# A change to a kernel

A Trainium2 kernel in raw Bass. Each change is traced through the code before it is run; then its result is given, and at the end why.

## The inputs

From the reference program:

~~~python
kernel_name = 'mk_gnn_resnorm_d2_gnn_r8_c6bc2f'
~~~

The reference program's inputs, by name, type and shape:

~~~text
x: float32 [6250, 128]
src: int32 [100000]
dst: int32 [100000]
edge_attr_32: float32 [100000, 32]
edge_weight1: float32 [100000, 1]
node_vec1: float32 [6250, 1]
L0_gnn_W: float32 [128, 128]
L0_gnn_b: float32 [128]
L1_gnn_w_src: float32 [128, 128]
L1_gnn_b_src: float32 [128]
L1_gnn_w_dst: float32 [128, 128]
L1_gnn_fc_w1: float32 [32, 64]
L1_gnn_fc_b1: float32 [64]
L1_gnn_fc_w2: float32 [64, 64]
L1_gnn_fc_b2: float32 [64]
L1_gnn_fc_w3: float32 [64, 128]
L1_gnn_fc_b3: float32 [128]
L1_gnn_w_sep: float32 [128, 256]
L1_gnn_b_sep: float32 [256]
L1_gnn_alpha_dot: float32 [1, 8, 16]
L1_gnn_w_proj: float32 [128, 128]
L1_gnn_b_proj: float32 [128]
~~~

## The kernel

This version passes the check below. Parts that the changes do not touch are left out, as marked.

~~~python
import numpy as np
from contextlib import ExitStack
N_NODES, N_EDGES, C = 6250, 100000, 128
P = 128
NB = (N_NODES + P - 1) // P
NP = NB * P
GE = 512
TPG = GE // P
NG = (N_EDGES + GE - 1) // GE
EP = NG * GE
NT = EP // P
NSB, GPS = 14, 14
# ... lines 13 to 15 left out
WIN = 64
HOLD, LAG = 16, 17
NW = NP + WIN
# ... lines 19 to 24 stand in the diff
DEG_STEPS = NT // DEG_T
HALF = NP // (NG // 2)
DP = NP * 8 // P
BIG = 1.0e30
LN_EPS = 1e-5
assert NSB * GPS == NG and NCH * CB == NB and DEG_STEPS * DEG_T == NT and HALF * (NG // 2) == NP and C % HALF == 0
assert (WB_ACT + WB_DVE + WB_POOL) * WB == NG and DP * P == NP * 8
def build(nc, a, out):
    import concourse.bass as bass
    from concourse import mybir
    f32, bf16, i32 = mybir.dt.float32, mybir.dt.bfloat16, mybir.dt.int32
    ALU, ACT, AX = mybir.AluOpType, mybir.ActivationFunctionType, mybir.AxisListType
    ds = bass.ds
# ... lines 38 to 43 stand in the diff
    sem = lambda name: top.enter_context(nc.semaphore(name))
    with top:
        acc = sbuf("acc", [P, 2, NW], f32)
        g_nodes = acc[:, 1, 0:NP].rearrange("p (b c) -> p b c", c=C)
        x1_nodes = sbuf("x1_nodes", [P, NB, C], f32)
        hold = sbuf("hold", [P, HOLD, GE], f32)
        gcn_acc = hold[:].rearrange("p a b -> p (a b)")[:, 0:NW]
        ratio8 = hold[:].rearrange("p a b -> p (a b)")
        src_i = sbuf("src_i", [P, NT + TPG], i32)
        dst_rel = sbuf("dst_rel", [P, NT + 2 * TPG], f32)
        win_i = sbuf("win_i", [P, NG + 2], i32)
        win_f = sbuf("win_f", [P, NG + 2], f32)
        last_f = sbuf("last_f", [P, NG], f32)
        win_iota = sbuf("win_iota", [P, NG + 2], f32)
        iota_i = sbuf("iota_i", [P, P], i32)
        iota_f = sbuf("iota_f", [P, P], f32)
# ... lines 60 to 65 left out
        slot_prev = sbuf("slot_prev", [P, 2, NG], f32)
        max_first = sbuf("max_first", [GPS * H, NSB], f32)
        max_last = sbuf("max_last", [GPS * H, NSB], f32)
        idx = sbuf("idx", [P, 4 * TPG], i32)
        gath = sbuf("gath", [P, 4, TPG, C], f32)
        onehot = sbuf("onehot", [P, 2, TPG, WIN], f32)
        mrad = sbuf("mrad", [P, 2, GE], f32)
        w_gcn = sbuf("w_gcn", [P, C], f32)
        w_sd = sbuf("w_sd", [P, 2 * C], f32)
        w1_bd = sbuf("w1_bd", [P, 2, P], f32)
        w2_bd = sbuf("w2_bd", [P, P], f32)
        w3_2 = sbuf("w3_2", [P, C], f32)
# ... lines 78 to 80 left out
        w_proj = sbuf("w_proj", [P, C], f32)
        b_gcn, b_src, b_proj = (sbuf(n, [P, C], f32) for n in ("b_gcn", "b_src", "b_proj"))
        b1_2, b2_2, b3, b_alpha, b_alpha_half, b_value = (sbuf(n, [P, 1], f32) for n in (
            "b1_2", "b2_2", "b3", "b_alpha", "b_alpha_half", "b_value"))
        neg_edge = sbuf("neg_edge", [GPS * H, GE + 1], f32)
        h_to_hv = sbuf("h_to_hv", [H, P], f32)
        bv_to_hv = sbuf("bv_to_hv", [H, P], f32)
        hv_to_h = sbuf("hv_to_h", [P, H], f32)
# ... lines 89 to 94 stand in the diff
            lo_b = sbuf("lo_b", [P, NT], bf16, st)
            iota_rep = sbuf("iota_rep", [P, P, DEG_T], bf16, st)
            hi_b = sbuf("hi_b", [P, NT], bf16, st)
            last_i = sbuf("last_i", [P, NG], i32, st)
            lo_hot = sbuf("lo_hot", [P, 2, P, DEG_T], bf16, st)
            hi_hot = sbuf("hi_hot", [P, 2, NB, DEG_T], bf16, st)
            xT = sbuf("xT", [P, CC], f32, st)
            attr = sbuf("attr", [P, 2, P], f32, st)
            ea_row = sbuf("ea_row", [P, 2, GE], f32, st)
            h1 = sbuf("h1", [P, 2 * P], f32, st)
            h2 = sbuf("h2", [P, 2 * P], f32, st)
        with ExitStack() as st:
            stage = sbuf("stage", [P, CC], f32, st)
# ... lines 108 to 110 left out
            std, rstd, shift = (sbuf(n, [P, CB], f32, st) for n in ("std", "rstd", "shift"))
            with ExitStack() as st3:
                xc = sbuf("xc", [P, CB, C], f32, st3)
                x1T = sbuf("x1T", [P, CC], f32, st3)
                ms_out = sbuf("ms_out", [P, 2, CB, C], f32, st3)
                md_rest = sbuf("md_rest", [P, CB, C], f32, st3)
                md_parts = sbuf("md_parts", [P, 2, CB, 3, C], bf16, st3)
            with ExitStack() as st5:
                scaled = sbuf("scaled", [P, CC], f32, st5)
                out_c = sbuf("out_c", [P, 2, CB, C], f32, st5)
                expand = sbuf("expand", [GPS * H, GPS, P], f32, st5)
                mrg = [sbuf(f"merge_{n}", [P, NG], f32, st5) for n in range(12)]
# ... lines 123 to 128 stand in the diff
            md_lz = sbuf("md_lz", [P, 2, C], bf16, st)
            hotT = sbuf("hotT", [P, 2, GE], bf16, st)
            msg = sbuf("msg", [P, 2, GE], f32, st)
            pre = sbuf("pre", [P, 2, GE], f32, st)
            tanh = sbuf("tanh", [P, 2, GE], f32, st)
            act_a = sbuf("act_a", [P, 2, GE], f32, st)
            wval = sbuf("wval", [P, 2, GE], f32, st)
            wts = sbuf("wts", [P, 2, TPG, H], f32, st)
            scores = sbuf("scores", [P, TPG, GPS * H], f32, st)
            seg_row = sbuf("seg_row", [GPS * H, GE], i32, st)
            fwd = sbuf("fwd", [GPS * H, GE], f32, st)
            seg_max = sbuf("seg_max", [GPS * H, GE], f32, st)
# ... lines 141 to 143 left out
        ps = top.enter_context(nc.psum_tensor("psum", [P, 8, 512], f32))
        psflat = ps[:].rearrange("p b n -> p (b n)")
        s_in = sem("s_inputs_loaded")
        s_const = sem("s_pool_constants")
        s_prep = sem("s_vector_prepared")
        s_xT = sem("s_xT_loaded")
        s_xw = sem("s_xw_product")
        s_xw_copied = sem("s_xw_copied")
        s_hot = sem("s_degree_onehots")
        s_in0, s_w0 = sem("s_dst_loaded"), sem("s_w_gcn_loaded")
        s_deg = sem("s_degree_products")
        s_sqrt, s_dis, s_g = sem("s_degree_sqrt"), sem("s_dis"), sem("s_g")
        s_gtab = sem("s_g_table_stored")
        s_idx = sem("s_indices_copied")
        s_g1 = [sem(f"s_pass1_rows_{j}") for j in range(4)]
        s_in1, s_ea = ([sem(f"s_{n}_{j}") for j in range(2)] for n in ("features_loaded", "edge_weights_loaded"))
        s_st1 = [sem(f"s_radial_stored_{j}") for j in range(2)]
        s_hot1, s_sum1, s_acc1 = sem("s_onehot1"), sem("s_sum1"), sem("s_acc1")
        s_l1, s_a1, s_l2, s_a2, s_l3, s_rad = (sem(n) for n in (
            "s_mlp1", "s_silu1", "s_mlp2", "s_silu2", "s_mlp3", "s_radial"))
        s_stage, s_t1, s_xin, s_x1, s_t2, s_x1T, s_mm, s_mso, s_mdo, s_mdp, s_x1c = (sem(n) for n in (
            "s_staged", "s_sums_turned", "s_x_chunk", "s_x1_chunk", "s_x1_turned", "s_x1T",
            "s_tables_product", "s_ms_ready", "s_md_ready", "s_md_parts", "s_x1_kept"))
        s_mst, s_mdt, s_padded = sem("s_ms_table_stored"), sem("s_md_table_stored"), sem("s_md_table_padded")
        s_zero = sem("s_acc_zeroed")
        s_ln1, s_ln2 = sem("s_ln_variance"), sem("s_ln_sqrt")
        s_g2 = [sem(f"s_pass2_rows_{j}") for j in range(2)]
        s_dst2, s_md2, s_rad2 = ([sem(f"s_{n}_loaded_{j}") for j in range(2)] for n in ("dst_row", "md_rows", "radial"))
        s_hotT, s_x, s_m, s_sepa, s_sepv, s_pre, s_held, s_u, s_sc = (sem(n) for n in (
            "s_hotT", "s_msg_sum", "s_msg", "s_alpha", "s_value", "s_pre", "s_held", "s_act", "s_scores"))
        s_v, s_agg, s_accd = sem("s_weighted"), sem("s_aggregated"), sem("s_accumulated")
        s_seg, s_sccopy, s_turn, s_shift, s_exp, s_back, s_p = (sem(n) for n in (
            "s_segment_rows", "s_scores_copied", "s_scores_turned", "s_shifted", "s_exp", "s_p_turned", "s_p"))
        s_mx, s_mxe, s_me, s_tot, s_wb = (sem(n) for n in (
# ... lines 178 to 183 stand in the diff
            "s_norm_steps", "s_ln_scales", "s_y_summed", "s_md_high_part", "s_md_middle_part", "s_md_rest", "s_weights_packed",
            "s_weights_inverted", "s_weights_unpacked", "s_weights_spread", "s_scaled", "s_totals_ready"))
        s_v_own, s_a_own, s_p_own = sem("s_vector_own"), sem("s_scalar_own"), sem("s_pool_own")
# ... lines 187 to 189 left out
        loads = [
            (src_i[:], a["srcE"]),
            (win_i[:], a["first"].partition_broadcast(P)), (last_i[:], a["last"].partition_broadcast(P)),
            (w_sd[:, 0:C], a["w_src"]), (w_sd[:, C:2 * C], a["w_dst"]),
# ... lines 194 to 206 left out
        def node_rows(tab, c):
            return tab[0:NP, :].rearrange("(b p) c -> p b c", p=P)[:, ds(c * CB, CB), :]
        def wait_past(eng, sem_, n):
            if not (isinstance(n, int) and n <= 0):
                eng.wait_ge(sem_, n)
        def write_back(eng, copy, first, end):
            with eng.Fori(first, end) as i:
# ... lines 214 to 219 stand in the diff
                    for j in range(2):
                        step(b, pair * 2 + j, pair, j, *parts)
            for k in range(4):
                step(0, k, k // 2, k % 2, True, k >= 1, k >= 2, False, None)
            pairs(0, 2, PPS, True, True, True, False, None)
            for k in range(6):
                step(1, k, k // 2, k % 2, True, True, True, k >= LAG - GPS, k if k < 4 else None)
            pairs(1, 3, PPS, True, True, True, True, None)
            with eng.Fori(2, NSB) as b:
# ... lines 229 to 236 left out
        def _(sp):
# ... lines 238 to 240 left out
            for dst, src in loads:
                sp.dma_start(dst, src).then_inc(s_in, 16)
            sp.wait_ge(s_const, 1)
            for dst, src in placed:
                sp.dma_start(dst, src).then_inc(s_in, 16)
# ... lines 246 to 249 left out
            sp.dma_start(g_tab.rearrange("(b p) c -> p b c", p=P), g_nodes).then_inc(s_gtab, 16)
            def load_attr(g, j):
                sp.dma_start(attr[:, j, :], a["attrT"][:, ds(g * P, P)]).then_inc(s_in1[j], 16)
            def load_ea(g, j):
                sp.dma_start(ea_row[:, j, :], a["ea_row"][:, ds(g * GE, GE)].partition_broadcast(P)).then_inc(s_ea[j], 16)
# ... lines 255 to 268 left out
            sp.dma_start(md_tab[NP:NW], zeros[:]).then_inc(s_padded, 16)
            def tables(c):
                sp.wait_ge(s_mso, c + 1)
                sp.sem_inc(s_store_seen, 1)
                wait_past(sp, s_mst, c * 16)
                sp.dma_start(node_rows(ms_tab, c), ms_out[:, ds(c % 2, 1)].rearrange("p o b c -> p (o b) c")).then_inc(s_mst, 16)
                sp.wait_ge(s_mdp, c + 1)
                sp.sem_inc(s_store_seen, 1)
                wait_past(sp, s_mdt, c * 16)
                sp.dma_start(md_tab[0:NP].rearrange("(b p) n c -> p b (n c)", p=P)[:, ds(c * CB, CB), :],
                             md_parts[:, ds(c % 2, 1)].rearrange("p o b n c -> p (o b) (n c)")).then_inc(s_mdt, 16)
            tables(0)
            with sp.Fori(1, NCH) as c:
                tables(c)
            sp.wait_ge(s_mst, 16 * NCH)
            sp.wait_ge(s_mdt, 16 * NCH)
# ... lines 285 to 290 stand in the diff
                w = sp.value_load(win_i[0:1, ds(g, 1)], min_val=0, max_val=NP - 1)
                sp.dma_start(md_hm[:, j, :], md_tab[ds(w, WIN), 0:2, :].rearrange("r n c -> n r c")).then_inc(s_md2[j], 16)
                sp.dma_start(md_lz[0:WIN, j, :], md_tab[ds(w, WIN), 2, :]).then_inc(s_md2[j], 16)
            def load_rad(g, j):
                sp.dma_start(mrad[:, j, :], rad_tab[ds(g, 1), :, :]).then_inc(s_rad2[j], 16)
            def next_loads(g, j):
                sp.wait_ge(s_hotT, g + 1)
                load_dst(g + 2, j)
                sp.wait_ge(s_x, g + 1)
# ... lines 300 to 302 left out
            def seg_load(b):
                rows = a["dst_row"][:, ds(b * (GPS * GE), GPS * GE)].rearrange("o (g e) -> g o e", g=GPS)
                sp.dma_start(seg_row[:], rows.broadcast_to([GPS, H, GE])).then_inc(s_seg, 16)
# ... lines 306 to 313 left out
            with sp.Fori(1, NSB - 1) as b:
# ... lines 315 to 319 left out
                with sp.Fori(2, PPS) as k:
                    for j in range(2):
                        next_loads(b * GPS + k * 2 + j, j)
            with sp.Fori(0, 2) as k:
# ... lines 324 to 327 left out
            with sp.Fori(2, PPS - 1) as k:
                for j in range(2):
                    next_loads(k * 2 + (j + (NSB - 1) * GPS), j)
# ... lines 331 to 336 stand in the diff
            sp.wait_ge(s_inv, 1)
            sp.dma_start(packed(acc[0:H, 1, 0:NP]), den_p[:, 1, :]).then_inc(s_unpacked, 16)
            sp.dma_start(packed(ratio8[0:H, 0:NP]), den_p[:, 2, :]).then_inc(s_unpacked, 16)
            def result(c):
                sp.wait_ge(s_y, c + 1)
                sp.sem_inc(s_store_seen, 1)
# ... lines 343 to 345 left out
            with sp.Fori(1, NCH) as c:
                result(c)
            sp.wait_ge(s_out, 16 * NCH)
        @block.gpsimd
        def _(pool):
# ... lines 351 to 361 left out
            nc.gpsimd.affine_select(out=hv_to_h[:], in_=hv_to_h[:], compare_op=ALU.not_equal, fill=1.0, base=0,
                                    pattern=[[-K, H]], channel_multiplier=1)
# ... lines 364 to 370 stand in the diff
                def arrived(i, m):
                    return i * (16 * TPG * 4 // R) + 16 * TPG * (m // R + 1)
                def step(i, first):
                    for n in range(4):
                        m = (n + 1) % 4
                        if not first or n == 3:
                            pool.wait_ge(sems[m % R], arrived(i if n == 3 else i - 1, m))
                            pool.sem_inc(s_slot, 1)
                        copy_list(i * 4 + (n + 1), m)
                        pool.wait_ge(s_idx, i * 4 + (n + 1 + copies_before))
                        pool.sem_inc(s_slot, 1)
# ... lines 382 to 391 stand in the diff
                    step(i, False)
# ... lines 393 to 398 stand in the diff
                nc.gpsimd.tensor_copy(x1_nodes[:, ds(c * CB, CB), :], xc[:]).then_inc(s_x1c, 1)
            def last_part(c):
                pool.wait_ge(s_mid, c + 1)
                pool.sem_inc(s_slot, 1)
                parts = lambda n: md_parts[:, ds(c % 2, 1), :, n].rearrange("p o b c -> p (o b) c")
                nc.gpsimd.tensor_tensor(md_rest[:], md_rest[:], parts(1), ALU.subtract).then_inc(s_part, 1)
                pool.wait_ge(s_part, c + 1)
                pool.sem_inc(s_slot, 1)
                nc.gpsimd.tensor_copy(parts(2), md_rest[:]).then_inc(s_mdp, 1)
            keep(0)
            with pool.Fori(1, NCH) as c:
                keep(c)
# ... lines 411 to 420 stand in the diff
            nc.gpsimd.affine_select(out=expand[:].rearrange("p g (h v) -> p g h v", h=H), in_=expand[:].rearrange("p g (h v) -> p g h v", h=H),
                                    compare_op=ALU.not_equal, fill=1.0, base=0,
# ... lines 423 to 425 left out
            nc.gpsimd.tensor_copy(marks[:, 2:3], marks[:, 3:4]).then_inc(s_wb, 1)
        @block.tensor
        def _(pe):
            mm = nc.tensor.matmul
# ... lines 430 to 462 left out
            def group1(i, n, first):
# ... lines 464 to 474 left out
                mm(ps[:, 2, 0:2 * P], w2_bd[:], h1[:], start=True, stop=True).then_inc(s_l2, 1)
                pe.wait_ge(s_hot1, g + 1)
                pe.wait_ge(s_g1[n], i * (16 * TPG) + 16 * TPG)
                if not start:
                    pe.wait_ge(s_acc1, g)
                for t in range(TPG):
                    last = mm(ps[:, 0, 0:WIN], gath[:, n, t, :], onehot[:, j, t, :], start=t == 0, stop=t == TPG - 1)
                last.then_inc(s_sum1, 1)
            for n in range(4):
                group1(0, n, True)
            with pe.Fori(1, NG // 4) as i:
# ... lines 486 to 491 stand in the diff
                for i in range(CB):
                    last = nc.tensor.transpose(psflat[:, i * P:i * P + P], stage[:, i * P:i * P + P], ident[:])
# ... lines 494 to 511 left out
            def x_of(g, q, j):
                pe.wait_ge(s_g2[j], q * (16 * TPG) + 16 * TPG)
# ... lines 514 to 519 left out
                last.then_inc(s_x, 1)
            def sep_of(g, j):
                pe.wait_ge(s_m, g + 1)
                wait_past(pe, s_pre, g)
                mm(ps[:, 2, :], w_alpha[:], msg[:, j, :], start=True, stop=True).then_inc(s_sepa, 1)
# ... lines 525 to 534 left out
            def agg_of(g, j):
                pe.wait_ge(s_v, g + 1)
                wait_past(pe, s_accd, g)
# ... lines 538 to 542 left out
                last.then_inc(s_agg, 1)
            def step4(b, k, pair, j, x, sep, sc, val, sm):
# ... lines 545 to 553 left out
                if val:
                    agg_of(g - LAG, 1 - j)
                if sm == 1:
                    pe.wait_ge(s_sccopy, b)
                    for t in range(TPG):
                        last = nc.tensor.transpose(ps[0:GPS * H, 6, t * P:t * P + P], scores[:, t, :], ident[:])
                    last.then_inc(s_turn, 1)
                if sm == 2:
                    pe.wait_ge(s_exp, b)
                    for t in range(TPG):
                        last = nc.tensor.transpose(ps[:, 6, t * GPS * H:(t + 1) * GPS * H], p_row[:, t * P:t * P + P], ident[0:GPS * H, 0:GPS * H])
# ... lines 565 to 576 stand in the diff
            pe.wait_ge(s_totals, 1)
            mm(ps[0:H, 3, 0:NG], hv_to_h[:], totals[:, 1, :], start=True, stop=True).then_inc(s_mx, 1)
            def spread(c):
                wait_past(pe, s_o, c)
                for n, (mat, src) in enumerate(((h_to_hv, acc[0:H, 1, :]), (bv_to_hv, ratio8[0:H, :]))):
                    for o in range(0, CC, 512):
                        w = min(512, CC - o)
                        last = mm(psflat[:, 1024 * n + o:1024 * n + o + w], mat[:], src[:, ds(c * CC + o, w)], start=True, stop=True)
                last.then_inc(s_spread, 1)
            def project(c):
                pe.wait_ge(s_o, c + 1)
                wait_past(pe, s_ysum, c + NCH)
# ... lines 589 to 600 left out
        def _(act):
# ... lines 602 to 606 left out
            af(dis[:], ps[:, 7, 0:NB], ACT.Sqrt, bias=1.0).then_inc(s_sqrt, 1)
            def group1(q, j, first):
# ... lines 609 to 612 left out
                af(h1[:], ps[:, 1, 0:2 * P], ACT.Silu, bias=b1_2[:]).then_inc(s_a1, 1)
# ... lines 614 to 616 left out
                af(h2[:], ps[:, 2, 0:2 * P], ACT.Silu, bias=b2_2[:]).then_inc(s_a2, 1)
            for j in range(2):
                group1(0, j, True)
            with act.Fori(1, NG // 2) as q:
                for j in range(2):
                    group1(q, j, False)
            def normalise(n, dst, sem_):
                act.wait_ge(s_ln1, n + 1)
                nc.scalar.sqrt(std[:], rstd[:]).then_inc(s_ln2, 1)
                act.wait_ge(s_ln3, n + 1)
# ... lines 627 to 633 stand in the diff
            def norm3b(c):
                wait_past(act, s_x1c, c)
                wait_past(act, s_t2, c)
# ... lines 637 to 641 left out
            def tables_parts(c, early):
                parts = lambda n: md_parts[:, ds(c % 2, 1), :, n].rearrange("p o b c -> p (o b) c")
                act.wait_ge(s_mm, c + 1)
                if not early:
                    act.wait_ge(s_mdt, (c - 1) * 16)
                nc.scalar.copy(parts(0), psflat[:, 3072:3072 + CC].rearrange("p (b c) -> p b c", c=C)).then_inc(s_hi, 1)
# ... lines 648 to 656 left out
            for c in (1, 2):
                chunk3(c, True)
            with act.Fori(3, NCH) as c:
# ... lines 660 to 666 stand in the diff
                sums = ps[:, 5, 0:2 * WIN].rearrange("p (a w) -> p a w", a=2)
                nc.scalar.copy(slot_prev[:, :, ds(g, 1)], acc[:, :, ds(w, 1)])
                nc.scalar.copy(slot_first[:, :, ds(g, 1)], sums[:, :, 0:1])
                nc.scalar.copy(acc[:, :, ds(w + 1, WIN - 1)], sums[:, :, 1:WIN]).then_inc(s_accd, 1)
            def step4(b, k, pair, j, x, sep, sc, val, sm):
                g = b * GPS + k
                if sep:
                    act.wait_ge(s_sepa, g)
                    wait_past(act, s_u, g - 2)
                    af(pre[:, 1 - j, :], ps[:, 2, :], ACT.Identity, bias=b_alpha[:])
                    af(tanh[:, 1 - j, :], ps[:, 2, :], ACT.Tanh, bias=b_alpha_half[:], scale=0.5).then_inc(s_pre, 1)
                    act.wait_ge(s_sepv, g)
                    if val:
                        act.wait_ge(s_v, g - (LAG - 1))
                    nc.scalar.copy(hold[:, ds((g - 1) % HOLD, 1), :], ps[:, 3, :]).then_inc(s_held, 1)
                if sm == 2:
# ... lines 683 to 690 stand in the diff
                act.wait_ge(s_mxe, n + 1)
                af(mrg[9 + n][:], mrg[9 + n][:], ACT.Exp).then_inc(s_me, 1)
            act.wait_ge(s_tot, 1)
            write_back(act, nc.scalar.copy, 0, WB_ACT)
            nc.scalar.copy(marks[:, 0:1], marks[:, 3:4]).then_inc(s_wb, 1)
            def norm5(c, early):
                if not early:
                    act.wait_ge(s_out, (c - 1) * 16)
                normalise(c + NCH, lambda i: out_c[:, ds(c % 2, 1), i, :], s_y)
            for c in range(2):
                norm5(c, True)
            with act.Fori(2, NCH) as c:
                norm5(c, False)
        @block.vector
        def _(dve):
            V = nc.vector
            tt, ts, stt = V.tensor_tensor, V.tensor_scalar, V.scalar_tensor_tensor
            own = [0]
            def chain(ins):
                own[0] += 1
                ins.then_inc(s_v_own, 1)
                dve.wait_ge(s_v_own, own[0])
# ... lines 713 to 720 left out
            def hots(s, j, first):
# ... lines 722 to 725 left out
                tt(hi_hot[:, j], iota_rep[:, 0:NB], tiles(hi_b, NB), ALU.is_equal).then_inc(s_hot, 1)
# ... lines 727 to 733 left out
            dve.wait_ge(s_xw_copied, NCH)
            tt(g_nodes, g_nodes, dis[:].unsqueeze(2).broadcast_to([P, NB, C]), ALU.mult).then_inc(s_g, 1)
            dve.wait_ge(s_in, N_IN)
            V.tensor_copy(part_f[:], part_i[:])
            V.tensor_copy(win_f[:], win_i[:])
            V.tensor_copy(last_f[:], last_i[:])
            V.memset(dst_rel[:, NT:], 0.0)
            V.tensor_copy(dst_rel[:, 0:NT], dst_i[:])
            ts(b_alpha_half[:], b_alpha[:], 0.5, None, ALU.mult)
            ts(a_dot[:], a_dot[:], 0.4, None, ALU.mult)
            tt(bv_to_hv[:], bv_to_hv[:], h_to_hv[:], ALU.mult)
            chain(V.memset(neg_edge[:], -BIG))
            chain(ts(part_w[0:WIN, :], part_f[0:WIN, :], 0.0, None, ALU.add))
            chain(ts(part_w[WIN:P, :], part_f[WIN:P, :], float(WIN), None, ALU.subtract))
# ... lines 748 to 754 stand in the diff
            def radial(g, q, j):
                dve.wait_ge(s_l3, g + 1)
                dve.wait_ge(s_ea[j], q * 16 + 16)
                wait_past(dve, s_st1[j], q * 16)
                halves = lambda z: z.rearrange("p (r e) -> p r e", r=2)
                stt(halves(mrad[:, j, :]), ps[:, 3:5, 0:2 * P], b3[:], halves(ea_row[:, j, :]), ALU.add, ALU.mult).then_inc(s_rad, 1)
            def group1(q, j, first):
# ... lines 762 to 764 left out
                w = dve.value_load(win_i[0:1, ds(g, 1)], min_val=0, max_val=NP - 1)
                wait_past(dve, s_acc1, g)
                prepare(q, j)
                dve.wait_ge(s_sum1, g + 1)
                window = gcn_acc[:, ds(w, WIN)]
                tt(window, window, ps[:, 0, 0:WIN], ALU.add).then_inc(s_acc1, 1)
# ... lines 771 to 775 left out
            def prepare(q, j):
                cols = lambda z, n: z[:, ds(n * HALF, HALF)]
                x1_flat = x1_nodes[:].rearrange("p b c -> p (b c)")
                if j == 0:
                    bias = b_gcn[:, ds(q % (C // HALF) * HALF, HALF)]
                    tt(cols(x1_flat, q), cols(x1_flat, q), bias, ALU.add)
                    if not (isinstance(q, int) and q == 0):
                        clear(q - 1)
                else:
                    stt(cols(x1_flat, q), cols(acc[:, 1, :], q), dis[:, ds(q // (C // HALF), 1)], cols(x1_flat, q), ALU.mult, ALU.add)
# ... lines 786 to 789 left out
            with dve.Fori(2, NG // 2) as q:
                for j in range(2):
                    group1(q, j, False)
# ... lines 793 to 798 stand in the diff
                    last = V.bn_stats(bn[:, i, :], y[:, i, :])
                last.then_inc(s_norm, 1)
                dve.wait_ge(s_norm, n * 4 + 2)
                dve.sem_inc(s_stats_seen, 1)
# ... lines 803 to 806 left out
                ts(rstd[:], mean_var[:, :, 1], LN_EPS, None, ALU.add).then_inc(s_ln1, 1)
# ... lines 808 to 812 left out
            def norm3(c):
# ... lines 814 to 820 left out
                V.tensor_copy(marks[:, 1:2], marks[:, 3:4]).then_inc(s_ysum, 1)
                statistics(c)
                scales(c)
            def tables3(c, early):
# ... lines 825 to 827 left out
                tt(ms_out[:, ds(c % 2, 1)].rearrange("p o b c -> p (o b) c"), psflat[:, 2048:2048 + CC].rearrange("p (b c) -> p b c", c=C),
                   b_src[:].unsqueeze(1).broadcast_to([P, CB, C]), ALU.add).then_inc(s_mso, 1)
                dve.wait_ge(s_hi, c + 1)
                wait_past(dve, s_mdp, c)
                tt(md_rest[:], psflat[:, 3072:3072 + CC].rearrange("p (b c) -> p b c", c=C),
                   md_parts[:, ds(c % 2, 1), :, 0].rearrange("p o b c -> p (o b) c"), ALU.subtract).then_inc(s_mdr, 1)
# ... lines 834 to 837 left out
            with dve.Fori(3, NCH) as c:
                norm3(c)
                tables3(c - 1, False)
            tables3(NCH - 1, False)
            dve.wait_ge(s_mso, NCH)
            dve.wait_ge(s_mdr, NCH)
# ... lines 844 to 856 stand in the diff
                tt(wval[:, j, :].rearrange("p (t h v) -> p t h v", t=TPG, h=H),
                   hold[:, ds(g % HOLD, 1), :].rearrange("p o (t h v) -> p (o t) h v", t=TPG, h=H), weights, ALU.mult).then_inc(s_v, 1)
            def maxima_of(b):
                dve.wait_ge(s_seg, b * 16 + 16)
                inner = neg_edge[:, 1:GE]
                tt(inner, seg_row[:, 1:GE], seg_row[:, 0:GE - 1], ALU.not_equal).then_inc(s_sm, 1)
                dve.wait_ge(s_sm, b * 4 + 1)
                ts(inner, inner, -BIG, None, ALU.mult).then_inc(s_sm, 1)
                dve.wait_ge(s_sm, b * 4 + 2)
                dve.wait_ge(s_turn, b + 1)
                turned = ps[0:GPS * H, 6, :]
                V.tensor_tensor_scan(fwd[:], neg_edge[:, 0:GE], turned, -BIG, ALU.add, ALU.max).then_inc(s_sm, 1)
                dve.wait_ge(s_sm, b * 4 + 3)
                V.tensor_tensor_scan(seg_max[:, ::-1], neg_edge[:, GE:0:-1], fwd[:, ::-1], -BIG, ALU.add, ALU.max).then_inc(s_sm, 1)
                dve.wait_ge(s_sm, b * 4 + 4)
                tt(shifted[:], turned, seg_max[:], ALU.subtract).then_inc(s_shift, 1)
                V.tensor_copy(max_first[:, ds(b, 1)], seg_max[:, 0:1])
                V.tensor_copy(max_last[:, ds(b, 1)], seg_max[:, GE - 1:GE]).then_inc(s_maxes, 1)
            def step4(b, k, pair, j, x, sep, sc, val, sm):
# ... lines 876 to 878 left out
                if sm == 3:
                    dve.wait_ge(s_back, b)
                    V.tensor_copy(p_edge[:].rearrange("p t g h -> p (t g h)"), ps[:, 6, 0:TPG * GPS * H]).then_inc(s_p, 1)
# ... lines 882 to 884 left out
                if x:
                    dve.wait_ge(s_x, g + 1)
                    dve.wait_ge(s_rad2[j], (b * PPS + pair) * 16 + 16)
                    tt(msg[:, j, :], ps[:, j, :], mrad[:, j, :], ALU.mult).then_inc(s_m, 1)
                    hotT_next(b, k, pair, j)
                if sep:
                    dve.wait_ge(s_pre, g)
                    wait_past(dve, s_sc, g - 2)
                    stt(act_a[:, 1 - j, :], tanh[:, 1 - j, :], 1.5, pre[:, 1 - j, :], ALU.add, ALU.mult).then_inc(s_u, 1)
                if sm == 1:
                    dve.wait_ge(s_sc, b * GPS)
                    V.tensor_copy(scores[:].rearrange("p t (g h) -> p g t h", g=GPS),
                                  ps[:, 4, 0:GPS * TPG * H].rearrange("p (g t h) -> p g t h", g=GPS, t=TPG)).then_inc(s_sccopy, 1)
            def hotT_next(b, k, pair, j):
                hotT_of(b * GPS + (k + 2), b * PPS + (pair + 1), j)
            for j in range(2):
                hotT_of(j, 0, j)
# ... lines 902 to 907 stand in the diff
            V.memset(cont, 0.0)
            V.memset(chained, 0.0)
            V.memset(m_lt, -BIG)
            V.memset(e_last, 0.0)
            chain(V.memset(e_chain, 0.0))
            V.tensor_copy(slot_first[:, 1, :], ps[:, 2, 0:NG])
            V.tensor_copy(slot_prev[:, 1, :], ps[:, 2, NG:2 * NG])
            V.tensor_copy(m_f.rearrange("p (b g) -> p g b", g=GPS), ps[:, 0, 0:NG].rearrange("p (g b) -> p g b", b=NSB))
            V.tensor_copy(m_l.rearrange("p (b g) -> p g b", g=GPS), ps[:, 1, 0:NG].rearrange("p (g b) -> p g b", b=NSB))
            tt(single, win_f[:, 0:NG], last_f[:], ALU.is_equal)
            chain(tt(cont[:, n1], win_f[:, n1], last_f[:, n0], ALU.is_equal))
            chain(tt(chained[:, n1], cont[:, n1], single[:, n0], ALU.mult))
# ... lines 920 to 926 left out
            tt(e_first, m_f, m_tot, ALU.subtract).then_inc(s_mxe, 1)
            chain(tt(e_last[:, n1], m_l[:, n0], m_tot[:, n1], ALU.subtract))
            ts(e_last, e_last, 0.0, None, ALU.min).then_inc(s_mxe, 1)
            chain(tt(e_chain[:, n1], m_tot[:, n0], m_tot[:, n1], ALU.subtract))
            ts(e_chain, e_chain, 0.0, None, ALU.min).then_inc(s_mxe, 1)
# ... lines 932 to 947 left out
            V.tensor_copy(totals[0:H, 1, :], ps[0:H, 3, 0:NG]).then_inc(s_tot, 1)
            dve.wait_ge(s_tot, 1)
            write_back(dve, V.tensor_copy, WB_ACT, WB_ACT + WB_DVE)
            V.tensor_copy(marks[:, 1:2], marks[:, 3:4]).then_inc(s_wb, 1)
# ... lines 952 to 954 left out
            tt(den_p[:, 2, :], den_p[:, 0, :], den_p[:, 1, :], ALU.mult).then_inc(s_inv, 1)
            def weigh5(c):
                dve.wait_ge(s_spread, c + 1)
                tt(scaled[:], psflat[:, 0:CC], acc[:, 0, ds(c * CC, CC)], ALU.mult).then_inc(s_scaled, 1)
            def add5(c):
                wait_past(dve, s_pr, c)
                dve.wait_ge(s_scaled, c + 1)
                tt(stage[:], psflat[:, 1024:1024 + CC], scaled[:], ALU.add).then_inc(s_o, 1)
            def norm5(c):
                dve.wait_ge(s_pr, c + 1)
                wait_past(dve, s_y, c)
                tt(y[:], psflat[:, 2048:2048 + CC].rearrange("p (b c) -> p b c", c=C), x1_nodes[:, ds(c * CB, CB), :], ALU.add).then_inc(s_norm, 1)
                dve.wait_ge(s_norm, c * 4 + (NCH * 4 + 1))
                V.tensor_copy(marks[:, 1:2], marks[:, 3:4]).then_inc(s_ysum, 1)
# ... lines 969 to 978 left out
def kernel(**inputs):
# ... lines 980 to 984 left out
    row = lambda x: np.ascontiguousarray(x.reshape(1, -1))
    pad = EP - N_EDGES
    src = np.concatenate([v["src"].astype(np.int32), np.zeros(pad, np.int32)])
    dst = np.concatenate([v["dst"].astype(np.int32), np.full(pad, NP - 1, np.int32)])
# ... lines 989 to 1015 left out
~~~

## The check

Each version is built for the chip and then run in the instruction-level simulator with its race detector on. The run must end, and the outputs must be finite and agree with the reference within bounds. A version can fail by a data race, a semaphore race, a deadlock, NaN or inf, wrong values, a read of memory that it has not written, or a refusal by the build. The simulator fills memory that was never written with NaN and refuses most reads of bytes that still belong to an earlier tile.

## Change 1, to the kernel above

~~~diff
--- before.py
+++ after.py
@@ -19,6 +19,7 @@
 CB = 7
 NCH = NB // CB
 CC = CB * P
+assert NW % WIN == 0
 H, K = 8, 16
 RAD, FC = 32, 64
 DEG_T = 14
@@ -38,6 +39,9 @@
     g_tab = nc.dram_tensor("g_tab", [NP, C], f32, kind="Internal").ap()
     ms_tab = nc.dram_tensor("ms_tab", [NP, C], f32, kind="Internal").ap()
     md_tab = nc.dram_tensor("md_tab", [NW, 3, C], bf16, kind="Internal").ap()
+    edge_rows = nc.dram_tensor("edge_rows", [EP, C], f32, kind="Internal").ap()
+    spill_wval = nc.dram_tensor("spill_wval", [NG, P, GE], f32, kind="Internal").ap()
+    spill_wts = nc.dram_tensor("spill_wts", [NG, P, TPG * H], f32, kind="Internal").ap()
     rad_tab = nc.dram_tensor("rad_tab", [NG, P, GE], f32, kind="Internal").ap()
     top = ExitStack()
     sbuf = lambda name, shape, dt, st=top: st.enter_context(nc.sbuf_tensor(name, shape, dt))
@@ -89,6 +93,11 @@
         ones_row = sbuf("ones_row", [1, P], f32)
         marks = sbuf("marks", [P, 4], f32)
         zeros = sbuf("zeros", [WIN, 3, C], bf16)
+        extra_i = sbuf("extra_i", [P, 3], i32)
+        ahead = sbuf("ahead", [P, 1], f32)
+        at_f, gap = sbuf("at_f", [P, 1], f32), sbuf("gap", [P, 1], f32)
+        at_i = sbuf("at_i", [P, 1], i32)
+        rel_w = sbuf("rel_w", [P, TPG], f32)
         with ExitStack() as st:
             dst_i = sbuf("dst_i", [P, NT], i32, st)
             lo_i, hi_i = (sbuf(n, [P, NT], i32, st) for n in ("lo_i", "hi_i"))
@@ -123,6 +132,11 @@
                 mrg2 = sbuf("mrg2", [P, 2, NG], f32, st5)
                 totals = sbuf("totals", [P, 2, NG], f32, st5)
                 den_p = sbuf("den_p", [P, 3, DP], f32, st5)
+        with ExitStack() as st:
+            far_f = sbuf("far_f", [P, 1], f32, st)
+            far_i = sbuf("far_i", [P, 1], i32, st)
+            far_md = sbuf("far_md", [P, 3, C], bf16, st)
+            far_row = sbuf("far_row", [P, C], f32, st)
         with ExitStack() as st:
             dst_row = sbuf("dst_row", [P, 2, GE], i32, st)
             md_hm = sbuf("md_hm", [P, 2, C], bf16, st)
@@ -178,6 +192,11 @@
             "s_max_product", "s_merge_shift", "s_merge_exp", "s_totals", "s_written_back"))
         s_o, s_pr, s_y, s_out = sem("s_o"), sem("s_projected"), sem("s_y_ready"), sem("s_out_stored")
         s_sm, s_maxes = sem("s_softmax_steps"), sem("s_group_maxima")
+        s_sum1_done, s_rows_ready, s_far_zero, s_fixed = (sem(n) for n in ("s_pass1_complete", "s_rows_ready", "s_md_table_cleared", "s_sums_complete"))
+        s_w1_free, s_w1_hot, s_w1_sum, s_w1_own, s_w1_rows, s_w1_idx = (sem(f"s_wide1_{n}") for n in ("free", "onehot", "sum", "own", "rows", "idx"))
+        s_far_own, s_far_dst, s_far_idx, s_far_rows, s_far_sum, s_far_st = (sem(f"s_far_{n}") for n in ("own", "dst", "idx", "rows", "sum", "stored"))
+        s_w2_free, s_w2_hot, s_w2_sum, s_w2_own, s_w2_rows, s_spill = (sem(f"s_wide2_{n}") for n in ("free", "onehot", "sum", "own", "rows", "spilled"))
+        s_spill_seen = sem("s_spill_seen")
         s_stats_seen, s_store_seen = sem("s_stats_seen"), sem("s_store_seen")
         s_slot, s_part = sem("s_slot_seen_free"), sem("s_part_steps")
         s_norm, s_ln3, s_ysum, s_hi, s_mid, s_mdr, s_packed, s_inv, s_unpacked, s_spread, s_scaled, s_totals = (sem(n) for n in (
@@ -214,6 +233,17 @@
                 at = [eng.value_load(win_i[0:1, ds(i * WB + n, 1)], min_val=0, max_val=NP - 1) for n in range(WB)]
                 for n in range(WB):
                     copy(acc[:, :, ds(at[n], 1)], totals[:, :, ds(i * WB + n, 1)])
+        def extra_windows(eng):
+            return eng.value_load(extra_i[0:1, 0:1], min_val=0, max_val=NP // WIN)
+        def any_wide(eng):
+            return eng.value_load(extra_i[0:1, 1:2], min_val=0, max_val=1)
+        def visits(eng, body, extra, after=None):
+            with eng.If(extra > 0):
+                with eng.Fori(0, extra) as k:
+                    with eng.Fori(0, NG) as g:
+                        body(k * NG + g, k, g)
+                    if after:
+                        after(k)
         def all_steps4(eng, step):
             def pairs(b, first, end, *parts):
                 with eng.Fori(first, end) as pair:
@@ -285,6 +315,18 @@
             sp.wait_ge(s_padded, 16)
             for j in range(2):
                 sp.wait_ge(s_st1[j], 16 * (NG // 2))
+            extra, wide = extra_windows(sp), any_wide(sp)
+            sp.sem_inc(s_far_st, 16)
+            with sp.If(wide > 0):
+                with sp.Fori(0, NT) as t:
+                    sp.wait_ge(s_far_sum, t + 1)
+                    sp.sem_inc(s_store_seen, 1)
+                    sp.dma_start(edge_rows[ds(t * P, P), :], far_row[:]).then_inc(s_far_st, 16)
+                sp.wait_ge(s_far_st, 16 * NT + 16)
+                with sp.Fori(0, NW // WIN) as n:
+                    sp.dma_start(md_tab[ds(n * WIN, WIN)], zeros[:]).then_inc(s_far_zero, 16)
+                sp.wait_ge(s_far_zero, 16 * (NW // WIN))
+            sp.sem_inc(s_rows_ready, 1)
             def load_dst(g, j):
                 sp.dma_start(dst_row[:, j, :], a["dst_row"][:, ds(g * GE, GE)].partition_broadcast(P)).then_inc(s_dst2[j], 16)
             def load_md(g, j):
@@ -331,6 +373,12 @@
             for j in range(2):
                 sp.wait_ge(s_hotT, NG - 1 + j)
                 load_dst(NG + j, j)
+            def load_spilled(n, k, g):
+                sp.wait_ge(s_w2_free, n + 1)
+                sp.sem_inc(s_store_seen, 1)
+                sp.dma_start(gath[:, 0].rearrange("p t c -> p (t c)"), spill_wval[ds(g, 1), :, :]).then_inc(s_w2_rows, 16)
+                sp.dma_start(gath[:, 1, 0, 0:TPG * H], spill_wts[ds(g, 1), :, :]).then_inc(s_w2_rows, 16)
+            visits(sp, load_spilled, extra)
             packed = lambda ap: ap.rearrange("h (i n) -> h i n", n=DP)
             sp.wait_ge(s_wb, 3)
             sp.dma_start(den_p[:, 0, :], packed(acc[0:H, 1, 0:NP])).then_inc(s_packed, 16)
@@ -364,7 +412,7 @@
             nc.gpsimd.memset(zeros[:], 0.0)
             nc.gpsimd.iota(iota_i[:], pattern=[[1, P]], base=0, channel_multiplier=0)
             nc.gpsimd.iota(part_i[:], pattern=[[0, 1]], base=0, channel_multiplier=1).then_inc(s_const, 1)
-            def gathers(tab, sems, used, copies_before):
+            def gathers(tab, sems, used, copies_before, narrow=None, wide=None):
                 R = len(sems)
                 def copy_list(g, n):
                     nc.gpsimd.tensor_copy(idx[:, n * TPG:(n + 1) * TPG], src_i[:, ds(g * TPG, TPG)]).then_inc(s_idx, 1)
@@ -382,10 +430,19 @@
                         if not (first and n < R):
                             pool.wait_ge(used, i * 4 + (n + 1 - R))
                             pool.sem_inc(s_slot, 1)
-                        for t in range(TPG):
-                            pool.indirect_dma_start(gath[:, n % R, t, :], None, tab,
-                                                    bass.IndirectOffsetOnAxis(idx[:, n * TPG + t:n * TPG + t + 1], 0)
-                                                    ).then_inc(sems[n % R], 16)
+                        def gather():
+                            for t in range(TPG):
+                                pool.indirect_dma_start(gath[:, n % R, t, :], None, tab,
+                                                        bass.IndirectOffsetOnAxis(idx[:, n * TPG + t:n * TPG + t + 1], 0)
+                                                        ).then_inc(sems[n % R], 16)
+                        if wide is None:
+                            gather()
+                            continue
+                        with pool.If(narrow > 0):
+                            gather()
+                        with pool.If(wide > 0):
+                            for t in range(TPG):
+                                pool.dma_start(gath[:, n % R, t, :], edge_rows[ds((i * 4 + n) * GE + t * P, P), :]).then_inc(sems[n % R], 16)
                 copy_list(0, 0)
                 step(0, True)
                 with pool.Fori(1, NG // 4) as i:
@@ -393,6 +450,21 @@
             pool.wait_ge(s_in, N_IN)
             pool.wait_ge(s_gtab, 16)
             gathers(g_tab, s_g1, s_sum1, 0)
+            for j in range(4):
+                pool.wait_ge(s_g1[j], 4 * TPG * NG)
+            pool.wait_ge(s_idx, NG + 1)
+            pool.wait_ge(s_prep, 1)
+            extra, wide = extra_windows(pool), any_wide(pool)
+            def gather_again(n, k, g):
+                pool.wait_ge(s_w1_free, n + 1)
+                pool.sem_inc(s_slot, 1)
+                nc.gpsimd.tensor_copy(idx[:, 0:TPG], src_i[:, ds(g * TPG, TPG)]).then_inc(s_w1_idx, 1)
+                pool.wait_ge(s_w1_idx, n + 1)
+                pool.sem_inc(s_slot, 1)
+                for t in range(TPG):
+                    pool.indirect_dma_start(gath[:, 0, t, :], None, g_tab, bass.IndirectOffsetOnAxis(idx[:, t:t + 1], 0)
+                                            ).then_inc(s_w1_rows, 16)
+            visits(pool, gather_again, extra)
             def keep(c):
                 pool.wait_ge(s_x1, c + 1)
                 pool.sem_inc(s_slot, 1)
@@ -411,10 +483,21 @@
                 last_part(c - 1)
             last_part(NCH - 1)
             pool.wait_ge(s_mst, 16 * NCH)
-            for j in range(4):
-                pool.wait_ge(s_g1[j], 4 * TPG * NG)
-            pool.wait_ge(s_idx, NG + 1)
-            gathers(ms_tab, s_g2, s_x, NG + 1)
+            pool.wait_ge(s_mdt, 16 * NCH)
+            pool.wait_ge(s_padded, 16)
+            with pool.If(wide > 0):
+                with pool.Fori(0, NT) as t:
+                    pool.wait_ge(s_far_dst, t + 1)
+                    pool.sem_inc(s_slot, 1)
+                    nc.gpsimd.tensor_copy(idx[:, 0:1], src_i[:, ds(t, 1)])
+                    nc.gpsimd.tensor_copy(idx[:, 1:2], far_i[:]).then_inc(s_far_idx, 1)
+                    pool.wait_ge(s_far_idx, t + 1)
+                    pool.sem_inc(s_slot, 1)
+                    for row, tab, n in ((gath[:, 0, 0, :], ms_tab, 0), (far_md[:].rearrange("p n c -> p (n c)"), md_tab.rearrange("r n c -> r (n c)"), 1)):
+                        pool.indirect_dma_start(row, None, tab, bass.IndirectOffsetOnAxis(idx[:, n:n + 1], 0)).then_inc(s_far_rows, 16)
+            pool.wait_ge(s_rows_ready, 1)
+            narrow = pool.value_load(extra_i[0:1, 2:3], min_val=0, max_val=1)
+            gathers(ms_tab, s_g2, s_x, NG + 1, narrow, wide)
             pool.wait_ge(s_accd, NG)
             nc.gpsimd.memset(expand[:], 0.0).then_inc(s_p_own, 1)
             pool.wait_ge(s_p_own, 2)
@@ -486,6 +569,15 @@
                 for n in range(4):
                     group1(i, n, False)
             l3(NG - 1)
+            pe.wait_ge(s_prep, 1)
+            extra = extra_windows(pe)
+            def sums_again(n, k, g):
+                pe.wait_ge(s_w1_rows, n * (16 * TPG) + 16 * TPG)
+                pe.wait_ge(s_w1_hot, n + 1)
+                for t in range(TPG):
+                    last = mm(ps[:, 0, 0:WIN], gath[:, 0, t, :], onehot[:, 0, t, :], start=t == 0, stop=t == TPG - 1)
+                last.then_inc(s_w1_sum, 1)
+            visits(pe, sums_again, extra)
             def turn_sums(c):
                 pe.wait_ge(s_stage, c + 1)
                 wait_past(pe, s_ysum, c)
@@ -565,12 +657,21 @@
                     last.then_inc(s_back, 1)
             pe.wait_ge(s_zero, 1)
             all_steps4(pe, step4)
+            def weighted_again(n, k, g):
+                pe.wait_ge(s_w2_rows, n * 32 + 32)
+                pe.wait_ge(s_w2_hot, n + 1)
+                for t in range(TPG):
+                    mm(ps[:, 5, 0:WIN], gath[:, 0, t, :], onehot[:, 0, t, :], start=t == 0, stop=t == TPG - 1)
+                for t in range(TPG):
+                    last = mm(ps[0:H, 5, WIN:2 * WIN], gath[:, 1, 0, t * H:t * H + H], onehot[:, 0, t, :], start=t == 0, stop=t == TPG - 1)
+                last.then_inc(s_w2_sum, 1)
+            visits(pe, weighted_again, extra)
             pe.wait_ge(s_const, 2)
             for n, src in enumerate((max_first, max_last)):
                 for g in range(GPS):
                     last = mm(ps[:, n, g * NSB:(g + 1) * NSB], expand[:, g, :], src[:], start=True, stop=True)
             last.then_inc(s_mx, 1)
-            pe.wait_ge(s_accd, NG)
+            pe.wait_ge(s_fixed, 1)
             for n, src in enumerate((slot_first, slot_prev)):
                 last = mm(ps[:, 2, n * NG:(n + 1) * NG], h_to_hv[:], src[0:H, 1, :], start=True, stop=True)
             last.then_inc(s_mx, 1)
@@ -627,7 +728,7 @@
                 for i in range(CB):
                     last = af(dst(i), y[:, i, :], ACT.Identity, bias=shift[:, i:i + 1], scale=rstd[:, i:i + 1])
                 last.then_inc(sem_, 1)
-            act.wait_ge(s_acc1, NG)
+            act.wait_ge(s_sum1_done, 1)
             def norm3(c):
                 wait_past(act, s_t1, c)
                 nc.scalar.copy(stage[:], gcn_acc[:, ds(c * CC, CC)]).then_inc(s_stage, 1)
@@ -660,7 +761,15 @@
                 chunk3(c, False)
             tables_x1T(NCH - 1)
             tables_parts(NCH - 1, False)
-            def accumulate(g):
+            act.wait_ge(s_prep, 1)
+            wide = any_wide(act)
+            def accumulate(g, j):
+                with act.If(wide > 0):
+                    act.wait_ge(s_v, g + 1)
+                    act.dma_start(spill_wval[ds(g, 1), :, :], wval[:, j, :]).then_inc(s_spill, 16)
+                    act.dma_start(spill_wts[ds(g, 1), :, :], wts[:, j].rearrange("p t h -> p (t h)")).then_inc(s_spill, 16)
+                    act.wait_ge(s_spill, g * 32 + 32)
+                    act.sem_inc(s_spill_seen, 1)
                 w = act.value_load(win_i[0:1, ds(g, 1)], min_val=0, max_val=NP - 1)
                 act.wait_ge(s_agg, g + 1)
                 wait_past(act, s_accd, g)
@@ -683,8 +792,7 @@
                     act.wait_ge(s_shift, b)
                     af(p_row[:], shifted[:], ACT.Exp).then_inc(s_exp, 1)
                 if val:
-                    accumulate(g - LAG)
-            act.wait_ge(s_prep, 1)
+                    accumulate(g - LAG, 1 - j)
             act.wait_ge(s_zero, 1)
             all_steps4(act, step4)
             for n in range(3):
@@ -748,7 +856,41 @@
             ts(win_iota[:], win_f[:], part_w[:], None, ALU.add)
             chain(tt(dst_rel[:, 0:NT].rearrange("p (g t) -> p g t", t=TPG), dst_rel[:, 0:NT].rearrange("p (g t) -> p g t", t=TPG),
                      win_f[:, 0:NG].unsqueeze(2).broadcast_to([P, NG, TPG]), ALU.subtract))
+            chain(tt(last_f[:], last_f[:], win_f[:, 0:NG], ALU.subtract))
+            chain(V.tensor_reduce(at_f[:], last_f[:], AX.X, ALU.max))
+            chain(V.tensor_copy(at_i[:], at_f[:]))
+            chain(ts(extra_i[:, 0:1], at_i[:], WIN.bit_length() - 1, None, ALU.arith_shift_right))
+            chain(ts(extra_i[:, 1:2], extra_i[:, 0:1], 1, None, ALU.min))
+            chain(ts(extra_i[:, 2:3], extra_i[:, 1:2], 0, None, ALU.is_equal))
+            chain(V.tensor_copy(last_f[:], last_i[:]))
             V.memset(gcn_acc, 0.0).then_inc(s_prep, 1)
+            dve.wait_ge(s_prep, 1)
+            extra, wide = extra_windows(dve), any_wide(dve)
+            def further_windows(free, hot, summed, steps, add):
+                V.memset(ahead[:], float(WIN)).then_inc(steps, 1)
+                V.tensor_copy(marks[:, 1:2], marks[:, 3:4]).then_inc(free, 1)
+                def visit(n, k, g):
+                    done = n * 3 + k
+                    dve.wait_ge(free, n + 1)
+                    dve.sem_inc(s_stats_seen, 1)
+                    dve.wait_ge(steps, done + 1)
+                    dve.sem_inc(s_stats_seen, 1)
+                    ts(at_f[:], win_f[:, ds(g, 1)], ahead[:], float(NP), ALU.add, ALU.min).then_inc(steps, 1)
+                    dve.wait_ge(steps, done + 2)
+                    dve.sem_inc(s_stats_seen, 1)
+                    V.tensor_copy(at_i[:], at_f[:])
+                    tt(gap[:], win_f[:, ds(g, 1)], at_f[:], ALU.subtract).then_inc(steps, 1)
+                    dve.wait_ge(steps, done + 3)
+                    dve.sem_inc(s_stats_seen, 1)
+                    ts(rel_w[:], dst_rel[:, ds(g * TPG, TPG)], gap[:], None, ALU.add).then_inc(steps, 1)
+                    dve.wait_ge(steps, done + 4)
+                    dve.sem_inc(s_stats_seen, 1)
+                    tt(onehot[:, 0], iota_f[:, 0:WIN].unsqueeze(1).broadcast_to([P, TPG, WIN]),
+                       rel_w[:].unsqueeze(2).broadcast_to([P, TPG, WIN]), ALU.is_equal).then_inc(hot, 1)
+                    w = dve.value_load(at_i[0:1, 0:1], min_val=0, max_val=NP)
+                    dve.wait_ge(summed, n + 1)
+                    add(w).then_inc(free, 1)
+                visits(dve, visit, extra, lambda k: ts(ahead[:], ahead[:], float(WIN), None, ALU.add).then_inc(steps, 1))
             def make_onehot(g, j):
                 return tt(onehot[:, j], iota_f[:, 0:WIN].unsqueeze(1).broadcast_to([P, TPG, WIN]),
                           dst_rel[:, ds(g * TPG, TPG)].unsqueeze(2).broadcast_to([P, TPG, WIN]), ALU.is_equal)
@@ -793,6 +935,11 @@
             radial(NG - 1, NG // 2 - 1, 1)
             dve.wait_ge(s_acc1, NG)
             V.memset(acc[:, :, NP - HALF:NW], 0.0)
+            def add_window(w):
+                window = gcn_acc[:, ds(w, WIN)]
+                return tt(window, window, ps[:, 0, 0:WIN], ALU.add)
+            further_windows(s_w1_free, s_w1_hot, s_w1_sum, s_w1_own, add_window)
+            V.tensor_copy(marks[:, 1:2], marks[:, 3:4]).then_inc(s_sum1_done, 1)
             def statistics(n):
                 dve.wait_ge(s_norm, n * 4 + 1)
                 for i in range(CB):
@@ -844,13 +991,31 @@
             V.memset(ps[:, 5, WIN:2 * WIN], 0.0).then_inc(s_zero, 1)
             dve.wait_ge(s_mdt, 16 * NCH)
             dve.wait_ge(s_mst, 16 * NCH)
+            with dve.If(wide > 0):
+                with dve.Fori(0, NT) as t:
+                    dve.wait_ge(s_far_st, t * 16 + 16)
+                    dve.sem_inc(s_stats_seen, 1)
+                    ts(far_f[:], dst_rel[:, ds(t, 1)], win_f[:, ds(t // TPG, 1)], None, ALU.add).then_inc(s_far_own, 1)
+                    dve.wait_ge(s_far_own, t * 3 + 1)
+                    dve.sem_inc(s_stats_seen, 1)
+                    V.tensor_copy(far_i[:], far_f[:]).then_inc(s_far_dst, 1)
+                    dve.wait_ge(s_far_rows, t * 32 + 32)
+                    dve.sem_inc(s_stats_seen, 1)
+                    tt(far_row[:], far_md[:, 0], far_md[:, 1], ALU.add).then_inc(s_far_own, 1)
+                    dve.wait_ge(s_far_own, t * 3 + 2)
+                    dve.sem_inc(s_stats_seen, 1)
+                    tt(far_row[:], far_row[:], far_md[:, 2], ALU.add).then_inc(s_far_own, 1)
+                    dve.wait_ge(s_far_own, t * 3 + 3)
+                    dve.sem_inc(s_stats_seen, 1)
+                    tt(far_row[:], far_row[:], gath[:, 0, 0, :], ALU.add).then_inc(s_far_sum, 1)
+            dve.wait_ge(s_rows_ready, 1)
             V.memset(md_lz[WIN:P], 0.0)
             def hotT_of(g, q, j):
                 dve.wait_ge(s_dst2[j], q * 16 + 16)
                 ts(hotT[:, j, :], dst_row[:, j, :], win_iota[:, ds(g, 1)], None, ALU.is_equal).then_inc(s_hotT, 1)
             def values_of(g, place, j):
                 dve.wait_ge(s_held, g + 1)
-                wait_past(dve, s_agg, g - 1)
+                wait_past(dve, s_accd, g - 1)
                 make_onehot(g, j)
                 weights = p_edge[:, :, ds(place, 1), :].rearrange("p t o h -> p t (o h)").unsqueeze(3).broadcast_to([P, TPG, H, K])
                 V.tensor_copy(wts[:, j], p_edge[:, :, ds(place, 1), :].rearrange("p t o h -> p t (o h)"))
@@ -902,6 +1067,17 @@
             all_steps4(dve, step4)
             cont, single, chained, fresh, m_f, m_l, m_tot, tmp, m_lt, e_first, e_last, e_chain = (m[:] for m in mrg)
             dve.wait_ge(s_accd, NG)
+            def add_windows(w):
+                window = acc[:, :, ds(w, WIN)]
+                return tt(window, window, ps[:, 5, 0:2 * WIN].rearrange("p (a w) -> p a w", a=2), ALU.add)
+            further_windows(s_w2_free, s_w2_hot, s_w2_sum, s_w2_own, add_windows)
+            with dve.If(wide > 0):
+                dve.wait_ge(s_w2_free, extra * NG + 1)
+                dve.sem_inc(s_stats_seen, 1)
+                with dve.Fori(0, NG) as g:
+                    w = dve.value_load(win_i[0:1, ds(g, 1)], min_val=0, max_val=NP - 1)
+                    V.tensor_copy(slot_prev[:, :, ds(g, 1)], acc[:, :, ds(w, 1)])
+            V.tensor_copy(marks[:, 1:2], marks[:, 3:4]).then_inc(s_fixed, 1)
             dve.wait_ge(s_mx, 2)
             n1 = slice(1, NG)
             n0 = slice(0, NG - 1)
~~~

### Trace

1. Hunks in order:
   - `assert NW % WIN == 0`.
   - DRAM `edge_rows`, `spill_wval`, `spill_wts`.
   - Small SBUF tiles `extra_i`, `ahead`, `at_f`, `gap`, `at_i`, `rel_w`, and a scope `far_*`.
   - 23 semaphores.
   - Helpers `extra_windows`, `any_wide`, `visits`.
   - SP: an If with the edge-row store, then `s_rows_ready`; `load_spilled` visits.
   - Pool: `narrow`/`wide` branches in `gathers`; the `s_g1`/`s_idx` waits move up; `gather_again`; the far gathers.
   - PE: `sums_again`, `weighted_again` (bank 5); `s_fixed` replaces `s_accd`.
   - ACT: `s_sum1_done` replaces `s_acc1`; `accumulate(g, j)` gains a spill branch; the `s_prep` wait moves up.
   - DVE: seven chained operations, `further_windows`, the far loop, `s_accd` in `values_of`, the repair of `slot_prev`.

2. Sizes. NB = 49, NP = 6272, NW = 6336 = 99 × 64, so the assert holds. NG = 196, EP = 100352, NT = 784. Persistent SBUF grows by 12+4+4+4+4+16 = 44 bytes before padding. `far_*` takes 4+4+768+512 = 1288 bytes in a scope that closes before `dst_row` (4096 bytes) opens, so the scope peak does not move. Some allocations are left out; growth is small. With 23 more, the printed semaphores come to 131, below the 256 on the core, of which some are reserved.

3. What is `extra` for these inputs? The chain is `last_f - win_f`, max over the groups, cast to int, `arith_shift_right` by 6. The passing kernel uses only one 64-column window per group, so a group spanning 64 or more nodes would have lost edges there. An average group spans about 512/16 = 32 nodes. The padded tail: group 195 holds 160 real edges and 352 with dst NP-1 = 6271; its first node lies near 6240, span about 31. So the max is below 64, `extra` = 0, `min(0,1)` = 0, `0 == 0` gives `narrow` = 1. The drawn inputs take the narrow branches.

4. Are the new chained operations ordered and legal? Each `chain` increments `s_v_own` and waits for the Python count; they are straight-line, so the count stays exact. `last_f` and `win_f` come from earlier copies followed by chained operations on the same in-order engine. The shift reads and writes int32 with an integer immediate; the min and the compare handle only small integers, exact in fp32. The final `chain(V.tensor_copy(last_f[:], last_i[:]))` restores `last_f` for the later `single` and `cont`. `last_i` belongs to the first scope, still in use at that point.

5. Who reads `extra_i`, and after what? DVE: `dve.wait_ge(s_prep, 1)`, on the memset after the chains. Pool, PE and ACT each have `wait_ge(s_prep, 1)` directly before. SP has no such line; it waits `s_st1[j]` ≥ 16·98, stores that depend on `s_rad`, which DVE's `radial` raises after its own `s_prep` wait. The lines issuing the stores are left out, but a radial store must follow `mrad`. Pool's `narrow` is read much later. All the reads follow the writes.

6. Pass 1 to phase 3. DVE waits `s_acc1` ≥ 196, memsets the tail of `acc`, memsets `ahead` (inc `s_w1_own`), copies `marks` (inc `s_w1_free`), skips `visits` since `extra > 0` is false, and copies `marks` again with `s_sum1_done`. ACT waits that instead of `s_acc1`; since DVE passed `s_acc1` ≥ 196 first, every addition into `gcn_acc` precedes ACT's read. The initialiser of `marks` is left out; the column copied is the same one that `norm3` already uses. PE and Pool skip their visits with the same `extra`.

7. Pool's moved waits: `s_g1[j]` ≥ 4·4·196 = 3136. Each slot sees 49 groups × 4 gathers × 16 = 3136, met exactly. `s_idx` ≥ 197: one first copy and 49·4 more, total 197. Both complete without needing phase 3, so moving them before `keep(0)` creates no cycle. Next, `s_mdt` ≥ 112 and `s_padded` ≥ 16 are supplied by SP's stores; the last `last_part(NCH - 1)` feeding `s_mdp` sits before the wait in Pool's program. No circular wait.

8. `s_rows_ready`: SP raises it after `s_mst`, `s_mdt`, `s_padded`, `s_st1`. Pool and DVE wait for it. Do any of those four need work behind the waits? The tables are finished before either waiter arrives, and the radial stores belong to pass 1. `s_far_st` gets 16 from SP; its only waits lie in the untaken far branches.

9. Pass 2 gathers. With `narrow` = 1, step (i=0, n=0..3) issues TPG = 4 indirect DMAs into `gath[:, n % 2]`, each +16 on `s_g2[n % 2]`: 64 per group, as `x_of` waits `q * (16 * TPG) + 16 * TPG`. The second branch does not run, so nothing is counted twice. The copy wait and the `used` wait stay outside the branches. Trips i = 1, 24, 48 repeat the pattern with `s_x` ≥ 4i+n-1 as the slot guard.

10. `values_of(g)` now waits `s_accd` ≥ g-1 instead of `s_agg`. Could this close a loop? ACT accumulates g-LAG at its step g and DVE's value step pairs with `g - LAG` by ACT's `s_v` wait. DVE's call lines are left out. So at step s DVE needs accumulate(s-19), done in ACT step s-2. For s = 19: values_of(2) needs `s_accd` ≥ 1, accumulate(0) in ACT step 17, which waits `s_agg` ≥ 1; PE's agg_of(0) needs `s_v` ≥ 1, values_of(0). All are older. For a block start, ACT at k=2 waits `s_shift` ≥ b; DVE at k=3 already waits `s_back`, which lies behind that same ACT exponential, so k=4 asks nothing new. On the data side, accumulate(g-2) follows `s_agg` ≥ g-1, so the reads of `wval`, `wts` and `onehot` by PE are still finished before the overwrite.

11. `accumulate(g, j)`: with g-17, the parity argument `1 - j` matches `agg_of(g - LAG, 1 - j)`. The spill branch is skipped, hence `s_spill` stays 0 and nobody waits on it outside. The remaining lines are unchanged. PE's bank 5 and ACT's read stay separated by `s_agg` and `s_accd`.

12. End of pass 2. DVE waits `s_accd` ≥ 196, memsets `ahead` (same engine, long after the first), skips the visits and the repair, raises `s_fixed`, then waits `s_mx` ≥ 2. PE raises the first `s_mx` after `s_const` ≥ 2, waits `s_fixed`, then raises the second. DVE does not need PE before `s_fixed`, so no cycle. PE's reads of `slot_first` and `slot_prev` follow ACT's copies through `s_accd` → DVE → `s_fixed`.

13. Build legality of the untaken code. The spill DMAs come from ACT, an HWDGE issuer; shapes such as `spill_wval[ds(g, 1), :, :]` against `[P, GE]` mirror `rad_tab`. `md_hm`-style reads are untouched. `weighted_again` writes 64-column f32 outputs in one bank with stationary widths 128 and 8. `gcn_acc[:, ds(w, WIN)]` with w ≤ NP ends at 6336 = NW. `Fori` with a register bound and `If` on an engine rest on builder behaviour that the Trainium skill does not say; nothing printed contradicts them.

14. Weighing: no cycle, no unordered access and no wrong count was found on the path that the inputs take. The riskiest new access is the engines' register load of `extra_i`, closed by the `wait_ge(s_prep, 1)` lines and, for SP, by `s_st1`. The riskiest altered wait is `s_accd` in `values_of`, closed by ACT's lag of two steps. The residual doubt is the builder's handling of the branches and the left-out tail steps. The forecast is that the version will pass.

Verdict before the run: it passes the check (chance of passing: 80 in 100).

### Result

The version failed with a data race.

~~~text
RaceCondition: Single-core race (core 0)
WRITE(marks) without proper synchronization with prior op WRITE(marks) which is DVE instruction #1027, but this WRITE is only synchronized with DVE instructions through #1022.
Prior Instruction I-5266 : DVE TensorCopy out=[dt.float32@marks_set+1:[[4, 128], [1, 1]]] in=[dt.float32@marks_set+3:[[4, 128], [1, 1]]]  update:S[s_wide1_free]++1
Current Instruction I-5341 : DVE TensorCopy out=[dt.float32@marks_set+1:[[4, 128], [1, 1]]] in=[dt.float32@marks_set+3:[[4, 128], [1, 1]]]  update:S[s_pass1_complete]++1
~~~

## Trying a fix

Both instructions in the message are DVE copies of column 3 of `marks` into column 1. The prior one (I-5266, #1027) raises `s_wide1_free` at the head of `further_windows`; the current one (I-5341) raises `s_pass1_complete`, which is `s_sum1_done`. With `extra` = 0 the visits are skipped, and with them every wait on `free`, so the second write follows the first with no semaphore between; DVE is synchronized only through #1022. Step 6 checked what is copied, not the repeated destination. Change 1 set it off by placing the first copy there. The same pair recurs in pass 2, before `s_fixed`, because the wait on `s_w2_free` stands under `wide > 0`. A repair can make DVE wait for the first copy on both routes; one wait inside `further_windows` serves both calls.

~~~diff
--- before.py
+++ after.py
@@ -870,4 +870,6 @@
                 V.memset(ahead[:], float(WIN)).then_inc(steps, 1)
                 V.tensor_copy(marks[:, 1:2], marks[:, 3:4]).then_inc(free, 1)
+                dve.wait_ge(free, 1)
+                dve.sem_inc(s_stats_seen, 1)
                 def visit(n, k, g):
                     done = n * 3 + k
~~~

The copy itself raises `free` to 1, so the new wait cannot hang, and it orders the copies that raise `s_sum1_done` and `s_fixed` in both passes. It stands outside the branch and counts a constant. On the wide route the visit's first wait asks for the same 1, and later increments come after the new wait. One more `s_stats_seen` per call is likely harmless. What remains is a later fault in pass 2 that this early stop hid. Chance of passing: 77 in 100.

The patched version passed the check.

The run confirms the cause: with `dve.wait_ge(free, 1)` outside the branch, the check passes. The patch cures the fault by ordering the two writes, and the whole change stays. It gives up only DVE's freedom to run past its first marker copy in each call. The twin before `s_fixed` and the added `sem_inc` were not tested alone, and nothing in the run shows the wide branches exercised; the patched version was not run on a chip.

## Why change 1 failed

The rule comes from the message: two overlapping writes on DVE need a wait or an explicit drain covering the earlier one; queue order is not accepted. Before the change, `statistics` followed the `s_ysum` copy in `norm3` and waited `s_norm`, and `norm5` waited `s_norm` before its own copy, so the uses of column 1 were apart.

On a chip these two writes look harmless: both copy column 3 into column 1, so either order leaves the same bytes, and every printed use of `marks` reads only column 3. The hazard that the Trainium skill's VectorE page measures is a stale same-engine read after write; here two writes store the same values. Only the checker objects.

The trace in hindsight. Step 6 went wrong. Of `marks` it noted only that the initialiser is left out, and looked at the source: "the column copied is the same one that `norm3` already uses". It did not look for a wait between the two writes. Having established in step 3 that `extra` is 0, the trace should have removed everything inside `visit`, including `dve.wait_ge(free, n + 1)`, before looking for that wait.

Step 12 repeats the miss: it looked for a cycle and at the reads of `slot_first` and `slot_prev`, not at the copies for `s_w2_free` and `s_fixed`. Its reason for the second memset of `ahead`, "same engine", is not one that the checker accepts by itself, though that memset passes in the patched version. Step 14's "no unordered access" therefore falls.

The recounted numbers stand: 23 semaphores, 44 and 1288 bytes, 3136 for `s_g1`, 197 for `s_idx`, 112 for `s_mdt`.

To carry over. When a change adds a write, a marker copy that only raises a semaphore included, check it against the previous write of any of the same bytes, even on the same engine, along each route that the run can take. A wait inside a body that the route skips orders nothing.
